# Retimed second-pass routing and shared-expert work beside the attention batches, with the unused tail pages of the expert output cleared

A Trainium2 kernel in Tile, reviewed for correctness before it was run.

## The reference

~~~python
import numpy as np
import jax
import jax.numpy as jnp
def _softmax(x, axis=-1):
    return jax.nn.softmax(x, axis=axis)
def _gelu(x):
    return jax.nn.gelu(x, approximate=True)
def _silu(x):
    return jax.nn.silu(x)
def _sigmoid(x):
    return jax.nn.sigmoid(x)
def _layernorm(x, axis=-1, eps=1e-05):
    m = jnp.mean(x, axis=axis, keepdims=True)
    v = jnp.var(x, axis=axis, keepdims=True)
    return (x - m) / jnp.sqrt(v + eps)
def _scatter_add(tgt, idx, src, axis=0):
    return tgt.at[idx].add(src)
def _segment_sum(src, seg, n):
    return jax.ops.segment_sum(src, seg, n)
kernel_name = 'mk_hybrid_d1_jaxref_r8_6d8276'
def setup_inputs(seed: int=0):
    np.random.seed(seed)
    _w = jnp.asarray
    def _L0_attn_a_setup():
        import jax, jax.numpy as jnp
        import numpy as np
        B, T, C = (8, 128, 256)
        def wkv(time_decay, time_first, k, v):
            w = -jnp.exp(time_decay)
            u = time_first
            b, t, c = k.shape
            k_t = jnp.transpose(k, (1, 0, 2))
            v_t = jnp.transpose(v, (1, 0, 2))
            def step(carry, kv):
                p, q, o = carry
                kt, vt = kv
                no = jnp.maximum(o, u + kt)
                A = jnp.exp(o - no)
                Bc = jnp.exp(u + kt - no)
                y = (A * p + Bc * vt) / (A * q + Bc)
                no2 = jnp.maximum(w + o, kt)
                A2 = jnp.exp(w + o - no2)
                B2 = jnp.exp(kt - no2)
                return ((A2 * p + B2 * vt, A2 * q + B2, no2), y)
            init = (jnp.zeros((b, c), k.dtype), jnp.zeros((b, c), k.dtype), jnp.full((b, c), -1e+38, k.dtype))
            _, y = jax.lax.scan(step, init, (k_t, v_t))
            return jnp.transpose(y, (1, 0, 2))
        key = jax.random.key(seed)
        k1, k2, k3, k4, k5 = jax.random.split(key, 5)
        x = jax.random.normal(k1, (B, T, C), dtype=jnp.float32)
        W_rvk = jax.random.normal(k2, (3 * C, C), dtype=jnp.float32) / np.sqrt(C).astype(np.float32)
        W_out = jax.random.normal(k3, (C, C), dtype=jnp.float32) / np.sqrt(C).astype(np.float32)
        time_decay = jax.random.normal(k4, (C,), dtype=jnp.float32) * 0.1
        time_first = jax.random.normal(k5, (C,), dtype=jnp.float32) * 0.1
        return {'x': x, 'W_rvk': W_rvk, 'W_out': W_out, 'time_decay': time_decay, 'time_first': time_first}
    _L0_attn_a_in = _L0_attn_a_setup()
    def _L0_attn_b_setup():
        import jax, jax.numpy as jnp
        import numpy as np
        B, S, HID, QK, H = (2, 256, 256, 256, 16)
        DK, DV = (QK // H, HID // H)
        EPS = 1e-05
        key = jax.random.key(seed)
        ks = jax.random.split(key, 8)
        sd = 1.0 / np.sqrt(HID)
        inp = {'x': jax.random.normal(ks[0], (B, S, HID), jnp.float32), 'wq': jax.random.normal(ks[1], (HID, QK), jnp.float32) * sd, 'bq': jnp.zeros((QK,), jnp.float32), 'wk': jax.random.normal(ks[2], (HID, QK), jnp.float32) * sd, 'bk': jnp.zeros((QK,), jnp.float32), 'wv': jax.random.normal(ks[3], (HID, HID), jnp.float32) * sd, 'bv': jnp.zeros((HID,), jnp.float32), 'wg': jax.random.normal(ks[4], (HID, HID), jnp.float32) * sd, 'bg': jnp.zeros((HID,), jnp.float32), 'wo': jax.random.normal(ks[5], (HID, HID), jnp.float32) * sd, 'bo': jnp.zeros((HID,), jnp.float32), 'gn_w': jnp.ones((HID,), jnp.float32), 'gn_b': jnp.zeros((HID,), jnp.float32), 'gamma': 1.0 - jnp.exp(jnp.linspace(-np.log(32.0), -np.log(512.0), H)).astype(jnp.float32)}
        return inp
    _L0_attn_b_in = _L0_attn_b_setup()
    def _L0_ffn_setup():
        import jax, jax.numpy as jnp
        import numpy as np
        B, T, D = (2, 128, 256)
        E, F, K = (64, 64, 4)
        S, HS = (2, 64 * 4)
        key = jax.random.key(seed)
        ks = jax.random.split(key, 9)
        s = 0.02
        f32 = jnp.float32
        return {'x': jax.random.normal(ks[0], (B, T, D), f32), 'router_w': jax.random.normal(ks[1], (D, E), f32) * s, 'router_bias': jnp.zeros((E,), f32), 'wg': jax.random.normal(ks[2], (E, D, F), f32) * s, 'wu': jax.random.normal(ks[3], (E, D, F), f32) * s, 'wd': jax.random.normal(ks[4], (E, F, D), f32) * s, 'swg': jax.random.normal(ks[5], (S, D, HS), f32) * s, 'swu': jax.random.normal(ks[6], (S, D, HS), f32) * s, 'swd': jax.random.normal(ks[7], (S, HS, D), f32) * s}
    _L0_ffn_in = _L0_ffn_setup()
    _d = {'L0_attn_a_x': _L0_attn_a_in['x'], 'L0_attn_a_W_rvk': _L0_attn_a_in['W_rvk'], 'L0_attn_a_W_out': _L0_attn_a_in['W_out'], 'L0_attn_a_time_decay': _L0_attn_a_in['time_decay'], 'L0_attn_a_time_first': _L0_attn_a_in['time_first'], 'L0_attn_b_wq': _L0_attn_b_in['wq'], 'L0_attn_b_bq': _L0_attn_b_in['bq'], 'L0_attn_b_wk': _L0_attn_b_in['wk'], 'L0_attn_b_bk': _L0_attn_b_in['bk'], 'L0_attn_b_wv': _L0_attn_b_in['wv'], 'L0_attn_b_bv': _L0_attn_b_in['bv'], 'L0_attn_b_wg': _L0_attn_b_in['wg'], 'L0_attn_b_bg': _L0_attn_b_in['bg'], 'L0_attn_b_wo': _L0_attn_b_in['wo'], 'L0_attn_b_bo': _L0_attn_b_in['bo'], 'L0_attn_b_gn_w': _L0_attn_b_in['gn_w'], 'L0_attn_b_gn_b': _L0_attn_b_in['gn_b'], 'L0_attn_b_gamma': _L0_attn_b_in['gamma'], 'L0_ffn_router_w': _L0_ffn_in['router_w'], 'L0_ffn_router_bias': _L0_ffn_in['router_bias'], 'L0_ffn_wg': _L0_ffn_in['wg'], 'L0_ffn_wu': _L0_ffn_in['wu'], 'L0_ffn_wd': _L0_ffn_in['wd'], 'L0_ffn_swg': _L0_ffn_in['swg'], 'L0_ffn_swu': _L0_ffn_in['swu'], 'L0_ffn_swd': _L0_ffn_in['swd']}
    _x0 = _d['L0_attn_a_x']
    _d['L0_attn_a_x'] = jax.random.normal(jax.random.fold_in(jax.random.key(seed), 1), (4, 1024, 256), dtype=_x0.dtype)
    del _x0
    return _d
def reference(L0_attn_a_x, L0_attn_a_W_rvk, L0_attn_a_W_out, L0_attn_a_time_decay, L0_attn_a_time_first, L0_attn_b_wq, L0_attn_b_bq, L0_attn_b_wk, L0_attn_b_bk, L0_attn_b_wv, L0_attn_b_bv, L0_attn_b_wg, L0_attn_b_bg, L0_attn_b_wo, L0_attn_b_bo, L0_attn_b_gn_w, L0_attn_b_gn_b, L0_attn_b_gamma, L0_ffn_router_w, L0_ffn_router_bias, L0_ffn_wg, L0_ffn_wu, L0_ffn_wd, L0_ffn_swg, L0_ffn_swu, L0_ffn_swd):
    def _L0_attn_a_ref(x, W_rvk, W_out, time_decay, time_first):
        import jax, jax.numpy as jnp
        import numpy as np
        B, T, C = (8, 128, 256)
        def wkv(time_decay, time_first, k, v):
            w = -jnp.exp(time_decay)
            u = time_first
            b, t, c = k.shape
            k_t = jnp.transpose(k, (1, 0, 2))
            v_t = jnp.transpose(v, (1, 0, 2))
            def step(carry, kv):
                p, q, o = carry
                kt, vt = kv
                no = jnp.maximum(o, u + kt)
                A = jnp.exp(o - no)
                Bc = jnp.exp(u + kt - no)
                y = (A * p + Bc * vt) / (A * q + Bc)
                no2 = jnp.maximum(w + o, kt)
                A2 = jnp.exp(w + o - no2)
                B2 = jnp.exp(kt - no2)
                return ((A2 * p + B2 * vt, A2 * q + B2, no2), y)
            init = (jnp.zeros((b, c), k.dtype), jnp.zeros((b, c), k.dtype), jnp.full((b, c), -1e+38, k.dtype))
            _, y = jax.lax.scan(step, init, (k_t, v_t))
            return jnp.transpose(y, (1, 0, 2))
        rvk = jnp.einsum('btc,dc->btd', x, W_rvk)
        r, v, k = jnp.split(rvk, 3, axis=-1)
        y = jax.nn.sigmoid(r) * wkv(time_decay, time_first, k, v)
        return jnp.einsum('btc,dc->btd', y, W_out)
    def _L0_attn_b_ref(x, wq, bq, wk, bk, wv, bv, wg, bg, wo, bo, gn_w, gn_b, gamma):
        import jax, jax.numpy as jnp
        import numpy as np
        B, S, HID, QK, H = (2, 256, 256, 256, 16)
        DK, DV = (QK // H, HID // H)
        EPS = 1e-05
        b, s, hid = x.shape
        h = gamma.shape[0]
        dk = wq.shape[1] // h
        dv = hid // h
        q = (x @ wq + bq).reshape(b, s, h, dk).transpose(0, 2, 1, 3)
        k = (x @ wk + bk).reshape(b, s, h, dk).transpose(0, 2, 1, 3)
        v = (x @ wv + bv).reshape(b, s, h, dv).transpose(0, 2, 1, 3)
        idx = jnp.arange(s)
        diff = idx[:, None] - idx[None, :]
        expn = jnp.maximum(diff, 0).astype(x.dtype)
        dmask = jnp.where(diff >= 0, gamma[:, None, None] ** expn, 0.0)
        scores = jnp.einsum('bhnd,bhmd->bhnm', q, k) * dmask
        ret = jnp.einsum('bhnm,bhmv->bhnv', scores, v)
        mean = ret.mean(axis=(2, 3), keepdims=True)
        var = ((ret - mean) ** 2).mean(axis=(2, 3), keepdims=True)
        norm = (ret - mean) * jax.lax.rsqrt(var + EPS)
        norm = norm * gn_w.reshape(h, dv)[None, :, None, :] + gn_b.reshape(h, dv)[None, :, None, :]
        ro = norm.transpose(0, 2, 1, 3).reshape(b, s, hid)
        gate = jax.nn.silu(x @ wg + bg)
        out = gate * ro @ wo + bo
        return out
    def _L0_ffn_ref(x, router_w, router_bias, wg, wu, wd, swg, swu, swd):
        import jax, jax.numpy as jnp
        import numpy as np
        B, T, D = (2, 128, 256)
        E, F, K = (64, 64, 4)
        S, HS = (2, 64 * 4)
        b, t, d = x.shape
        flat = x.reshape(b * t, d)
        n = flat.shape[0]
        logits = flat @ router_w
        scores = jax.nn.softmax(logits, axis=-1)
        _, topk_idx = jax.lax.top_k(logits + router_bias, K)
        topk_scores = jnp.take_along_axis(scores, topk_idx, axis=-1)
        topk_scores = topk_scores / topk_scores.sum(axis=-1, keepdims=True)
        comb = jnp.zeros((n, E), dtype=flat.dtype).at[jnp.arange(n)[:, None], topk_idx].set(topk_scores)
        g = jax.nn.silu(jnp.einsum('nd,edf->nef', flat, wg))
        u = jnp.einsum('nd,edf->nef', flat, wu)
        routed = jnp.einsum('ne,nef,efd->nd', comb, g * u, wd)
        sg = jax.nn.silu(jnp.einsum('nd,sdh->nsh', flat, swg))
        su = jnp.einsum('nd,sdh->nsh', flat, swu)
        shared = jnp.einsum('nsh,shd->nd', sg * su, swd)
        return (routed + shared).reshape(b, t, d)
    x = L0_attn_a_x
    x = x + _L0_attn_a_ref(_layernorm(x, axis=-1), L0_attn_a_W_rvk, L0_attn_a_W_out, L0_attn_a_time_decay, L0_attn_a_time_first)
    x = x + _L0_ffn_ref(_layernorm(x, axis=-1), L0_ffn_router_w, L0_ffn_router_bias, L0_ffn_wg, L0_ffn_wu, L0_ffn_wd, L0_ffn_swg, L0_ffn_swu, L0_ffn_swd)
    x = x + _L0_attn_b_ref(_layernorm(x, axis=-1), L0_attn_b_wq, L0_attn_b_bq, L0_attn_b_wk, L0_attn_b_bk, L0_attn_b_wv, L0_attn_b_bv, L0_attn_b_wg, L0_attn_b_bg, L0_attn_b_wo, L0_attn_b_bo, L0_attn_b_gn_w, L0_attn_b_gn_b, L0_attn_b_gamma)
    x = x + _L0_ffn_ref(_layernorm(x, axis=-1), L0_ffn_router_w, L0_ffn_router_bias, L0_ffn_wg, L0_ffn_wu, L0_ffn_wd, L0_ffn_swg, L0_ffn_swu, L0_ffn_swd)
    return x
_drawn_inputs = setup_inputs
def setup_inputs(seed=0):
    import zlib
    import numpy as np
    out = dict(_drawn_inputs(seed))
    spreads = {'L0_attn_b_bq': (0.0, 0.1),
     'L0_attn_b_bk': (0.0, 0.1),
     'L0_attn_b_bv': (0.0, 0.1),
     'L0_attn_b_bg': (0.0, 0.1),
     'L0_attn_b_bo': (0.0, 0.1),
     'L0_attn_b_gn_w': (1.0, 0.2),
     'L0_attn_b_gn_b': (0.0, 0.1),
     'L0_ffn_router_bias': (0.0, 0.8)}
    factors = {'L0_attn_a_time_decay': 2.845,
     'L0_attn_a_time_first': 3.613,
     'L0_ffn_router_w': 8.0,
     'L0_ffn_wg': 8.0,
     'L0_ffn_wu': 8.0,
     'L0_ffn_wd': 8.0}
    for name, (base, spread) in spreads.items():
        noise = np.random.default_rng([zlib.crc32(name.encode()), seed]).standard_normal(out[name].shape)
        drawn = base * np.exp(spread * noise) if base else spread * noise
        out[name] = jnp.asarray(drawn.astype(out[name].dtype))
    for name, factor in factors.items():
        out[name] = (out[name] * factor).astype(out[name].dtype)
    return out
~~~

## The kernel before

This version gave wrong values:

~~~text
output 0 (4, 1024, 256): relative error 1.129e-01 (under 2e-2 is asked for); farthest at (2, 130, 217): 17.855310440063477 for -6.6427226066589355
~~~

Parts that the change does not touch are left out, as marked.

~~~python
from contextlib import ExitStack
import numpy as np
import concourse.bass as bass
import concourse.tile as tile
from concourse import mybir
from concourse._compat import with_exitstack
from concourse.masks import make_identity
F32 = mybir.dt.float32
BF16 = mybir.dt.bfloat16
I32 = mybir.dt.int32
U32 = mybir.dt.uint32
AF = mybir.ActivationFunctionType
ALU = mybir.AluOpType
AX = mybir.AxisListType
PSUM = bass.MemoryType.PSUM
DRAM = bass.MemoryType.DRAM
SP = mybir.EngineType.SP
P = 128
D = 256
KC = D // P
SEG = 512
TT = SEG // P
E = 64
F = 64
TOPK = 4
EPS = 1e-5
H = 16
HD = D // H
HPB = P // HD
GR = 32
NG = P // GR
CH = 128
CAP = 60.0
QS = 256
def bc(ap, axis, n):
# ... lines 36 to 38 left out
    return a.to_broadcast(shape)
def track(steps, lo, hi):
    return [(lo + (hi - lo) * n / len(steps), step) for n, step in enumerate(steps)]
def merge(*tracks):
    for _, step in sorted((s for t in tracks for s in t), key=lambda s: s[0]):
        step()
@with_exitstack
def hybrid_kernel(ctx: ExitStack, tc: tile.TileContext, a: dict, out: bass.AP):
    nc = tc.nc
    B, T, _ = a["x"].shape
    N = B * T
    NSEG = N // SEG
    SPB = T // SEG
    NS = a["swd"].shape[0] // P
    NPAGE = (N * TOPK + E * (P - 1)) // P
    NPAIR = (NPAGE + 1) // 2
    MOST = min(NPAIR, (N * TOPK // P + E // 2 + 4) // 2)
    def seg_dram(t, i):
        b, s = divmod(i, SPB)
        return t[b, s * SEG : (s + 1) * SEG, :].rearrange("(t p) d -> p t d", p=P)
    const = ctx.enter_context(tc.tile_pool(name="const", bufs=1))
    dram = ctx.enter_context(tc.tile_pool(name="dram", bufs=1, space=DRAM))
    psum = ctx.enter_context(tc.tile_pool(name="psum", bufs=3, space=PSUM))
    def bank(tag, name, shape=None):
        return psum.tile(shape or [P, SEG], F32, tag=tag, bufs=dict(A=4, B=3, C=1)[tag], name=name)
    ident = const.tile([P, P], F32, name="ident")
    make_identity(nc, ident)
    eps_t = const.tile([P, 1], F32, name="eps_t")
    nc.vector.memset(eps_t, EPS)
    xs = [const.tile([P, TT, D], F32, name=f"x{i}") for i in range(NSEG)]
    nc.sync.dma_start(out=xs[0], in_=seg_dram(a["x"], 0))
    ones = const.tile([P, P], BF16, name="ones")
    nc.vector.memset(ones, 1.0)
    upper = const.tile([P, P], BF16, name="upper")
    nc.gpsimd.affine_select(
        out=upper, in_=ones, compare_op=ALU.is_ge, fill=0.0, base=-1,
        pattern=[[1, P]], channel_multiplier=-1,
    )
    experts_i = const.tile([P, E], I32, name="experts_i")
    nc.gpsimd.iota(experts_i, pattern=[[1, E]], base=0, channel_multiplier=0)
    experts = const.tile([P, E], F32, name="experts")
    nc.vector.tensor_copy(out=experts, in_=experts_i)
    none = const.tile([P, E], F32, name="none")
    nc.vector.memset(none, 0.0)
    none_b = const.tile([P, E], BF16, name="none_b")
    nc.vector.memset(none_b, 0.0)
    first_row = const.tile([P, P], BF16, name="first_row")
    nc.gpsimd.memset(first_row, 0.0)
    nc.gpsimd.memset(first_row[0:1, :], 1.0)
    pages_i = const.tile([P, 2], I32, name="pages_i")
    nc.gpsimd.iota(pages_i, pattern=[[1, 2]], base=0, channel_multiplier=2)
    pages = const.tile([P, 2], F32, name="pages")
    nc.vector.tensor_copy(out=pages, in_=pages_i)
    wr_sb = const.tile([P, KC, E], F32, name="wr_sb")
    rbias = const.tile([P, E], F32, name="rbias")
    WD = KC * 2 * F
    wx = dram.tile([E, P, WD + P], F32, name="wx")
    sent = dram.tile([NPAIR * P, 2, D], F32, name="sent")
    made = dram.tile([NPAIR * P, 2, D], F32, name="made")
    rows_sent = sent.rearrange("r j d -> (r j) d")
    rows_made = made.rearrange("r j d -> (r j) d")
    def pairs_until(i):
        return min(NPAIR, (((i + 1) * SEG * TOPK + E * (P - 1)) // P + 1) // 2)
    PACE, LAG = 2, 7.0
    big = ctx.enter_context(tc.tile_pool(name="big", bufs=1))
    def wide(n, name):
        return big.tile([P, 4 * D], F32, tag=f"wide{n}", name=name)
    def load_router():
        nc.sync.dma_start(out=wr_sb, in_=a["router_w"].rearrange("(k p) f -> p k f", p=P))
        nc.sync.dma_start(out=rbias, in_=a["router_bias"].partition_broadcast(P))
    def load_shared(what, place=wide):
        got = []
        for n, w in enumerate(("swg", "swu", "swd")):
            t = place(n, f"{what}{w}").rearrange("p (k f) -> p k f", f=a[w].shape[1])
            nc.sync.dma_start(out=t, in_=a[w].rearrange("(k p) f -> p k f", p=P))
            got.append(t)
        return got
    def clear_pages(zeros, lo, hi):
        nc.sync.dma_start(
            out=sent[lo * P : hi * P].rearrange("(c p) j d -> p c (j d)", p=P),
            in_=bc(zeros, 1, hi - lo),
        )
    def lay_out_experts():
        for k in range(KC):
            for j, w in enumerate((a["wg"], a["wu"])):
                c = (k * 2 + j) * F
                nc.sync.dma_start(
                    out=wx[:, :, c : c + F],
                    in_=w[k * P : (k + 1) * P, :].rearrange("p (e f) -> e p f", f=F),
                )
        for h in range(2):
            nc.sync.dma_start(
                out=wx[:, h * F : (h + 1) * F, WD:],
                in_=a["wd"][:, h * P : (h + 1) * P].rearrange("(e f) d -> e f d", f=F),
            )
    W, Z = 2 * CH, CH - 1
    tab = dram.tile([P, H, W], F32, name="tab")
    def layernorm(pool, tiles, i, rows=None):
        n = len(tiles)
        mv = pool.tile([P, n, 2], F32, tag="ln_mv", name=f"mv_{i}")
        for t, xt in enumerate(tiles):
            st = pool.tile([P, 6], F32, tag="ln_st", name=f"st_{i}_{t}")
            nc.vector.bn_stats(out=st, in_=xt)
            nc.vector.bn_aggr(out=mv[:, t, :], in_=st)
        rstd = pool.tile([P, n], F32, tag="ln_rstd", name=f"rstd_{i}")
        nc.scalar.activation(out=rstd, in_=mv[:, :, 1], func=AF.Sqrt, bias=eps_t)
        nc.vector.reciprocal(out=rstd, in_=rstd)
        off = pool.tile([P, n], F32, tag="ln_off", name=f"off_{i}")
        nc.vector.scalar_tensor_tensor(
            out=off, in0=mv[:, :, 0], scalar=-1.0, in1=rstd, op0=ALU.mult, op1=ALU.mult
        )
        where, bufs = rows or (pool, 2)
        xn = where.tile([P, n, D], F32, tag="ln_xn", bufs=bufs, name=f"xn_{i}")
        for t, xt in enumerate(tiles):
            nc.scalar.activation(
                out=xn[:, t, :], in_=xt, func=AF.Identity, scale=rstd[:, t : t + 1],
                bias=off[:, t : t + 1],
            )
        return xn
    def transposed(xn, n, xnT, i):
        for k in range(KC):
            tp = bank("B", f"tp_{i}_{k}", [P, n * P])
            for t in range(n):
                nc.tensor.transpose(
                    tp[:, t * P : (t + 1) * P], xn[:, t, k * P : (k + 1) * P], ident
                )
            nc.any.tensor_copy(out=xnT[:, k, :], in_=tp)
    class Ffn:
        def __init__(self, name, pool, keep, deep):
            self.name, self.pool, self.keep = name, pool, keep
            self.deep = deep
            self.xnT, self.pick, self.turned, self.weights = {}, {}, None, None
            self.rows = (pool, 2)
            self.end, self.room = none, None
            self.upto = self.keep.tile([P, NSEG, E], F32, tag="upto", bufs=1, name=f"upto_{name}")
        def route(self, i):
            pool, nm = self.pool, f"{self.name}{i}"
            st = {}
            def norm():
                st["xn"] = layernorm(pool, [xs[i][:, t, :] for t in range(TT)], nm, self.rows)
                self.xnT[i] = self.turned(i)
                transposed(st["xn"], TT, self.xnT[i], nm)
            def logits():
                xnT = self.xnT[i]
# ... lines 183 to 189 left out
                lg = pool.tile([P, TT, E], F32, tag="lg", name=f"lg_{nm}")
                nc.scalar.copy(out=lg, in_=lp)
                st["lg"] = lg
            def pick():
                lg = st["lg"]
                sel = pool.tile([P, TT, E], F32, tag="sel", bufs=1, name=f"sel_{nm}")
                nc.vector.tensor_add(out=sel, in0=lg, in1=bc(rbias, 1, TT))
                m8 = pool.tile([P, TT, 8], F32, tag="m8", name=f"m8_{nm}")
                ix = pool.tile([P, TT, 8], U32, tag="ix", name=f"ix_{nm}")
                for t in range(TT):
                    nc.vector.max(out=m8[:, t, :], in_=sel[:, t, :])
                    nc.vector.max_index(out=ix[:, t, :], in_max=m8[:, t, :], in_values=sel[:, t, :])
                ixf = pool.tile([P, TT, TOPK], F32, tag="ixf", name=f"ixf_{nm}")
                nc.vector.tensor_copy(out=ixf, in_=ix[:, :, :TOPK])
                oh = pool.tile([P, TT, TOPK, E], BF16, tag="oh", bufs=1, name=f"oh_{nm}")
# ... lines 205 to 209 left out
            def rank():
# ... lines 211 to 213 left out
                for k in range(TOPK):
                    for t in range(TT):
                        terms.append((rk[:, t, :], upper, oh[:, t, k, :]))
                        n = TT - t
                        terms.append((rk[:, t + 1 :, :], ones, bc(oh[:, t, k, :], 1, n)))
                room = bc(self.room if i else none_b, 1, TT + 1)
                nc.tensor.matmul(rk, lhsT=first_row, rhs=room, start=True, stop=False)
# ... lines 221 to 223 left out
            def place():
                rk, end = st["rk"], self.end
                total = rk[:, TT, :]
                def small(n, dt=F32):
                    return pool.tile([P, E], dt, tag=f"bk_{n}", bufs=1, name=f"{n}_{nm}")
# ... lines 229 to 242 left out
                nc.vector.scalar_tensor_tensor(
                    out=jump, in0=jump, scalar=float(P), in1=end, op0=ALU.mult, op1=ALU.subtract
                )
                pos, far = (
                    pool.tile([P, TT, E], F32, tag=n, bufs=b, name=f"{n}_{nm}")
# ... lines 248 to 252 left out
                )
                nc.vector.tensor_add(out=far, in0=far, in1=bc(end, 1, TT))
                nc.vector.tensor_add(out=pos, in0=rk[:, :TT, :], in1=far)
                if i + 1 < NSEG:
# ... lines 257 to 262 left out
                    self.end = pool.tile([P, E], F32, tag="bk_end", name=f"end_{nm}")
                    nc.vector.tensor_add(out=self.end, in0=end, in1=more)
                    self.room = pool.tile([P, E], BF16, tag="bk_room", name=f"room_{nm}")
                    with nc.allow_low_precision("whole numbers from -127 to 0"):
# ... lines 267 to 271 left out
            def of_picked(oh, v, what):
                tmp = pool.tile([P, TT, TOPK, E], F32, tag="tmp", bufs=1, name=f"{what}t_{nm}")
                nc.vector.tensor_mul(out=tmp, in0=oh, in1=bc(v, 2, TOPK))
                got = self.keep.tile([P, TT * TOPK], F32, tag=what, name=f"{what}_{nm}")
# ... lines 276 to 279 left out
            def weigh():
                row = of_picked(st["oh"], st["pos"], "row")
                to, sl, pg = (
                    self.keep.tile([P, TT * TOPK], U32, tag=n, bufs=b, name=f"{n}_{nm}")
# ... lines 284 to 303 left out
                mx = pool.tile([P, TT], F32, tag="mx", name=f"mx_{nm}")
                nc.vector.tensor_reduce(out=mx, in_=wv, axis=AX.X, op=ALU.max)
                nc.vector.tensor_sub(out=wv, in0=wv, in1=bc(mx, 2, TOPK))
                nc.scalar.activation(out=w, in_=w, func=AF.Exp)
                sm = pool.tile([P, TT], F32, tag="sm", name=f"sm_{nm}")
# ... lines 309 to 312 left out
            def send(t):
                for k in range(TOPK):
                    c = t * TOPK + k
                    ins = nc.gpsimd.indirect_dma_start(
                        out=rows_sent[: pairs_until(i) * 2 * P, :],
                        out_offset=bass.IndirectOffsetOnAxis(ap=st["to"][:, c : c + 1], axis=0),
                        in_=st["xn"][:, t, :], in_offset=None,
# ... lines 320 to 326 left out
        def shared(self, i):
            nm = f"{self.name}{i}"
            st = {}
            def up(c):
                if c == 0:
                    st["h"] = self.pool.tile([P, NS, SEG], F32, tag="sh", bufs=1, name=f"sh_{nm}")
# ... lines 333 to 357 left out
        def plan(self):
            before = self.pool.tile([P, 2, NSEG * E], F32, tag="tmp", bufs=1, name=f"before_{self.name}")
# ... lines 360 to 363 left out
            taking = self.pool.tile([P, 2], F32, tag="taking", bufs=1, name=f"taking_{self.name}")
            nc.vector.tensor_reduce(out=taking, in_=before, axis=AX.X, op=ALU.add)
            self.used = self.pool.tile([P, 1], I32, tag="used", bufs=1, name=f"used_{self.name}")
            nc.vector.tensor_copy(out=self.used, in_=self.upto[:, NSEG - 1, E - 1 :])
            self.owner = self.pool.tile([P, 2], I32, tag="plan", bufs=1, name=f"owner_{self.name}")
# ... lines 369 to 372 left out
        def rest(self, pool):
            n = nc.values_load(
                self.used[0:1, 0:1], min_val=0, max_val=2 * NPAIR,
                skip_runtime_bounds_check_because="place() counts at most NPAGE pages",
            )
            with tc.If(n > 2 * MOST):
                merge(track(self.routed(pool, MOST, NPAIR), 0, 1))
        def routed(self, pool, lo, hi):
            st = {}
            def load(p):
                nm = f"{self.name}{p}"
                _, got = nc.values_load_multi_w_load_instructions(
                    self.owner[p : p + 1, :], engines=[SP], min_val=0, max_val=E - 1,
                    skip_runtime_bounds_check_because="place() counts at most E - 1 experts",
                )
                x = pool.tile([P, 2, D], F32, tag="rx", bufs=self.deep[0], name=f"rx_{nm}")
                w = pool.tile([P, 2, WD + P], F32, tag="rw", bufs=self.deep[0], name=f"rw_{nm}")
                nc.sync.dma_start(out=x, in_=sent[p * P : (p + 1) * P])
                for j, e in enumerate(got):
                    nc.sync.dma_start(
# ... lines 393 to 395 left out
            def up(p):
# ... lines 397 to 403 left out
                xT = pool.tile([P, KC, 2, P], F32, tag="rxT", bufs=2, name=f"rxT_{nm}")
                nc.vector.tensor_copy(out=xT, in_=tp)
                s["xT"] = xT
            def mid(p):
# ... lines 408 to 415 left out
                act = pool.tile([P, 2, P], F32, tag="rs", bufs=2, name=f"rs_{nm}")
                nc.scalar.activation(out=act[F:], in_=gu[:F], func=AF.Silu)
                h = pool.tile([P, 2, P], F32, tag="rh", bufs=2, name=f"rh_{nm}")
# ... lines 419 to 421 left out
            def down(p):
                nm, s = f"{self.name}{p}", st.pop(p)
                y = pool.tile([P, 2, D], F32, tag="ry", bufs=self.deep[1], name=f"ry_{nm}")
                for c in range(2):
                    r = slice(c * F, (c + 1) * F)
                    yp = bank("B", f"rp_{nm}_{c}", [P, 2, P])
                    for j in range(2):
                        nc.tensor.matmul(
                            yp[:, j, :], lhsT=s["h"][r, j, :], rhs=s["w"][r, j, WD:],
                            start=True, stop=True,
                        )
                    copy = nc.vector.tensor_copy if c and p < pairs_until(0) else nc.scalar.copy
                    copy(out=y[:, :, c * P : (c + 1) * P], in_=yp)
                nc.scalar.dma_start(out=made[p * P : (p + 1) * P], in_=y)
            def step(p):
                if p < hi:
                    load(p)
                for d, f in ((2, up), (3, mid), (4, down)):
                    if lo <= p - d < hi:
                        f(p - d)
            return [lambda p=p: step(p) for p in range(lo, hi + 4)]
        def gather(self, i, pool):
            nm, s = f"{self.name}{i}", self.pick[i]
            late = pairs_until(i) > MOST
            ready = [NPAIR if late else min(MOST, pairs_until(i) + PACE * t) for t in range(TT)]
            got = {}
            def fetch(t):
                y = pool.tile([P, TOPK, D], F32, tag="gy", bufs=self.deep[2], name=f"gy_{nm}_{t}")
                for k in range(TOPK):
                    c = t * TOPK + k
                    nc.gpsimd.indirect_dma_start(
                        out=y[:, k, :], out_offset=None,
                        in_=rows_made[: ready[t] * 2 * P, :],
                        in_offset=bass.IndirectOffsetOnAxis(ap=s["to"][:, c : c + 1], axis=0),
                    )
                got[t] = y
            def add(t):
                for k in range(TOPK):
                    c = t * TOPK + k
                    tc.keep_in_program_order(nc.vector.scalar_tensor_tensor(
                        out=xs[i][:, t, :], in0=got[t][:, k, :], scalar=s["w"][:, c : c + 1],
                        in1=xs[i][:, t, :], op0=ALU.mult, op1=ALU.add,
                    ))
            return [lambda t=t: fetch(t) for t in range(TT)], [lambda t=t: add(t) for t in range(TT)]
        def gathers(self, pool, last=NSEG):
            out, behind = [], MOST + 4
            for i in range(last):
                at = pairs_until(i) + 3.5
                if pairs_until(i) > MOST:
                    at, behind = behind, behind + PACE * TT
                fetch, add = self.gather(i, pool)
                out += [track(fetch, at, at + PACE * TT), track(add, at + LAG, at + LAG + PACE * TT)]
            return out
    def stage_1(ctx: ExitStack, ffn, pf):
        pa = ctx.enter_context(tc.tile_pool(name="pa", bufs=1))
        rvk = pa.tile([P, KC, 3 * D], F32, name="rvk")
        wout = pa.tile([P, KC, D], F32, name="wout")
        w_t = pa.tile([P, KC], F32, name="w_t")
        u_t = pa.tile([P, KC], F32, name="u_t")
        nc.sync.dma_start(out=rvk, in_=a["W_rvk"].rearrange("(k p) d -> p k d", p=P))
        nc.sync.dma_start(out=w_t, in_=a["time_decay"])
        nc.sync.dma_start(out=u_t, in_=a["time_first"])
        nc.sync.dma_start(out=wout, in_=a["W_out"].rearrange("(k p) d -> p k d", p=P))
        load_router()
        ffn.weights = load_shared("f1_")
        nc.sync.dma_start(out=xs[1], in_=seg_dram(a["x"], 1))
        zeros = pa.tile([P, 2 * D], F32, name="zeros")
        nc.vector.memset(zeros, 0.0)
        done = 0
        for i in range(NSEG):
            if i > 1:
                nc.sync.dma_start(out=xs[i], in_=seg_dram(a["x"], i))
            clear_pages(zeros, done, pairs_until(i))
            done = pairs_until(i)
        w_neg = pa.tile([P, KC], F32, name="w_neg")
        nc.scalar.activation(out=w_neg, in_=w_t, func=AF.Exp)
        nc.vector.tensor_scalar_mul(out=w_t, in0=w_neg, scalar1=-1.0)
        u_cap, cap = pa.tile([P, KC], F32, name="u_cap"), pa.tile([P, 1], F32, name="cap")
        nc.vector.tensor_scalar(
            out=u_cap, in0=u_t, scalar1=-1.0, scalar2=CAP, op0=ALU.mult, op1=ALU.add
        )
        nc.vector.memset(cap, CAP)
        carry = {}
        def wkv(i):
            st = {}
            def norm():
                xn = layernorm(pf, [xs[i][:, t, :] for t in range(TT)], f"a{i}")
                st["xnT"] = pa.tile([P, KC, SEG], F32, tag="xnTa", bufs=2, name=f"xnT_a{i}")
                transposed(xn, TT, st["xnT"], f"a{i}")
            def project(hf, what):
                ps = bank("A", f"rvk_{i}_{hf}_{what}")
                lo = what * D + hf * P
                for k in range(KC):
                    nc.tensor.matmul(
                        ps, lhsT=rvk[:, k, lo : lo + P], rhs=st["xnT"][:, k, :],
                        start=(k == 0), stop=(k == KC - 1),
                    )
                return ps
            def work(tag, hf, width=SEG, bufs=2):
                return pa.tile([P, width], F32, tag=tag, bufs=bufs, name=f"{tag}_{i}_{hf}")
            def inputs(hf):
                r, v, k = work("r", hf, bufs=3), work("v", hf, bufs=3), work("k", hf)
                nc.scalar.copy(out=k, in_=project(hf, 2))
                nc.scalar.copy(out=v, in_=project(hf, 1))
                nc.scalar.activation(out=r, in_=project(hf, 0), func=AF.Sigmoid)
                st[hf] = dict(r=r, v=v, k=k)
            def start(t, hf, n, first):
                if i % SPB == 0:
                    nc.vector.memset(t[:, 0:1], first)
                else:
                    nc.vector.tensor_copy(out=t[:, 0:1], in_=carry[hf][n][:, SEG:])
                carry.setdefault(hf, {})[n] = t
            def weights(hf):
                s = st[hf]
                k = s["k"]
                o = work("o", hf, SEG + 1, bufs=3)
                start(o, hf, "o", -1e38)
                nc.vector.tensor_tensor_scan(
                    out=o[:, 1:], data0=w_t[:, hf : hf + 1].to_broadcast([P, SEG]), data1=k,
                    initial=o[:, 0:1], op0=ALU.add, op1=ALU.max,
                )
                nc.vector.tensor_sub(out=k, in0=k, in1=o[:, :SEG])
                a2, b2, c = (work(n, hf) for n in ("a2", "b2", "c"))
                nc.scalar.activation(out=a2, in_=k, func=AF.Relu, bias=w_neg[:, hf : hf + 1])
                nc.scalar.activation(
                    out=b2, in_=k, func=AF.Relu, scale=-1.0, bias=w_t[:, hf : hf + 1]
                )
                nc.scalar.activation(
                    out=c, in_=k, func=AF.Relu, scale=-1.0, bias=u_cap[:, hf : hf + 1]
                )
                nc.scalar.activation(out=a2, in_=a2, func=AF.Exp, scale=-1.0)
                nc.scalar.activation(out=b2, in_=b2, func=AF.Exp, scale=-1.0)
                nc.scalar.activation(out=c, in_=c, func=AF.Exp, scale=-1.0, bias=cap)
                s.update(a2=a2, b2=b2, c=c)
            def sums(hf):
                s = st[hf]
                v, a2, b2, c = (s[n] for n in ("v", "a2", "b2", "c"))
                p, q = (work(n, hf, SEG + 1, bufs=3) for n in "pq")
                start(q, hf, "q", 0.0)
# ... lines 561 to 568 left out
                y = pa.tile([P, SEG], F32, tag=f"y{hf}", bufs=2, name=f"y_{i}_{hf}")
# ... lines 570 to 589 left out
        g16 = const.tile([H, 1], F32, name="g16")
        nc.sync.dma_start(out=g16, in_=a["gamma"])
        pw16 = pf.tile([H, W], F32, tag="lg", name="pw16")
# ... lines 593 to 605 left out
        for i in range(NSEG):
            norm, inputs, weights, sums, output = wkv(i)
            at = 2 * i
            tracks.append([(at - 2.9, norm)])
            for hf in range(KC):
                tracks.append([
                    (at + hf - 2 + 0.1 * n, lambda f=f, hf=hf: f(hf))
                    for n, f in ((0, inputs), (10, weights), (20, sums))
                ])
            tracks.append(track([lambda f=output, h=h: f(h) for h in range(TT // 2)], at + 1.6, at + 1.7))
            choose, send = ffn.route(i)
            tracks.append(track(choose, at + 1.8, at + 3.3))
            tracks.append(track(send, at + 3.3, at + 3.4))
            if i + 1 < NSEG:
                behind = max(0, i - NSEG + 4)
                tracks.append(track(ffn.shared(i), at + 2.2 + 2 * behind, at + 4.2 + 2 * behind))
        merge(*tracks)
        ffn.plan()
    def stage_2(ctx: ExitStack):
        pb = ctx.enter_context(tc.tile_pool(name="pb", bufs=1))
        pw = ctx.enter_context(tc.tile_pool(name="pw", bufs=2))
        NQ = T // QS
        CPQ = QS // CH
# ... lines 629 to 632 left out
        cols = {n: pb.tile([P, KC], F32, name=f"b_{n}") for n in ("bq", "bk", "bg", "gn_w", "gn_b")}
        for n, t in cols.items():
            nc.sync.dma_start(out=t, in_=a[n])
        bv_bc = pb.tile([P, D], F32, name="bv_bc")
        bo_3 = pb.tile([3, D], F32, name="bo_3")
        nc.sync.dma_start(out=bv_bc, in_=a["bv"].partition_broadcast(P))
        nc.sync.dma_start(out=bo_3, in_=a["bo"].partition_broadcast(3))
        bo_rows = pb.tile([3, D], BF16, name="bo_rows")
        part = pw.tile([3, D], BF16, tag="bo_part", bufs=1, name="bo_part")
        sums = pw.tile([3, D], F32, tag="bo_sums", bufs=1, name="bo_sums")
# ... lines 643 to 652 left out
        decay = pb.tile([P, H, CH], F32, name="decay")
# ... lines 654 to 657 left out
        qdec = pb.tile([P, KC, CH], F32, name="qdec")
# ... lines 659 to 666 left out
        hmask = pb.tile([P, HPB], F32, name="hmask")
# ... lines 668 to 676 left out
        odd = pb.tile([P, 2], F32, name="odd")
# ... lines 678 to 680 left out
        bq2 = pb.tile([P, KC, 2], F32, name="bq2")
        nc.vector.tensor_mul(out=bq2, in0=bc(cols["bq"], 2, 2), in1=bc(odd, 1, KC))
        stay = pb.tile([P, KC, P], F32, name="stay")
# ... lines 684 to 687 left out
        v_wide = [pb.tile([P, H // 2, 2, GR], F32, name=f"v_wide{n}") for n in range(2)]
# ... lines 689 to 695 left out
        hmean = pb.tile([P, HPB, HD], F32, name="hmean")
        nc.vector.tensor_scalar_mul(out=hmean, in0=bc(hmask, 2, HD), scalar1=1.0 / HD)
        def xtile(b, t):
            i, t = divmod(b * (T // P) + t, TT)
            return xs[i][:, t, :]
        def normed(b, s, what):
            xnT = pw.tile([P, KC, QS], F32, tag="xnTb", bufs=1, name=f"xnT_{what}{b}_{s}")
# ... lines 703 to 719 left out
        def batch(b):
            retT = pb.tile([P, KC, T], F32, tag="retT", name=f"retT_{b}")
            gT = pb.tile([P, KC, T], F32, tag="gT", name=f"gT_{b}")
            seg, ch, S = {}, {}, {}
            def enter(j):
                s, jj = divmod(j, CPQ)
                nm = f"{b}_{j}"
                if jj == 0:
                    xnT = normed(b, s, "b")
                    kT = pw.tile([P, KC, QS], F32, tag="kT", bufs=1, name=f"kT_{nm}")
                    qx = pw.tile([P, KC, CPQ, 2, CH], F32, tag="qx", bufs=1, name=f"qx_{nm}")
                    qs = pw.tile([P, KC, CPQ, CH], F32, tag="qs", name=f"qs_{nm}")
# ... lines 732 to 766 left out
                kd = pw.tile([P, H, HD], F32, tag="kd", name=f"kd_{nm}")
# ... lines 768 to 772 left out
                new = pw.tile([P, KC, P], F32, tag="S", name=f"S_{nm}")
# ... lines 774 to 800 left out
            def decayed(j, g):
                pm = pw.tile([P, KC, 2, CH], F32, tag="pm", bufs=5, name=f"pm_{b}_{j}_{g}")
# ... lines 803 to 833 left out
            def stats():
                FM = 512
                mv = pw.tile([P, KC, 2], F32, tag="gmv", name=f"gmv_{b}")
                for k in range(KC):
                    st = pw.tile([P, T // FM, 6], F32, tag="gst", name=f"gst_{b}_{k}")
# ... lines 839 to 842 left out
                mean = pw.tile([P, KC], F32, tag="gmean", name=f"gmean_{b}")
                dev = pw.tile([P, KC], F32, tag="gdev", name=f"gdev_{b}")
                scale = pw.tile([P, KC], F32, tag="gscale", name=f"gscale_{b}")
# ... lines 846 to 857 left out
                nc.vector.tensor_sub(out=mean, in0=cols["gn_b"], in1=mean)
                state.update(shift=mean, scale=scale)
            def output(s):
                shift, scale = state["shift"], state["scale"]
                c = slice(s * QS, (s + 1) * QS)
                for k in range(KC):
                    nc.scalar.activation(
                        out=retT[:, k, c], in_=retT[:, k, c], func=AF.Identity,
                        scale=scale[:, k : k + 1], bias=shift[:, k : k + 1],
                    )
                nc.vector.tensor_mul(out=gT[:, :, c], in0=retT[:, :, c], in1=gT[:, :, c])
                for t in range(s * CPQ, (s + 1) * CPQ):
                    op = bank("C", f"op_{b}_{t}", [P, D])
                    nc.tensor.matmul(op, lhsT=ones[:3, :], rhs=bo_rows, start=True, stop=False)
                    for k in range(KC):
                        nc.tensor.matmul(
                            op, lhsT=gT[:, k, t * P : (t + 1) * P], rhs=wo[:, k, :],
                            start=False, stop=(k == KC - 1),
                        )
                    xt = xtile(b, t)
                    nc.vector.tensor_add(out=xt, in0=op, in1=xt)
            return (
                [lambda j=j, g=g: part(j, g) for j in range(T // CH + 1) for g in range(NG)]
                + [stats]
                + [lambda s=s: output(s) for s in range(NQ)]
            )
        return batch
    keep = ctx.enter_context(tc.tile_pool(name="keep", bufs=NSEG))
    pf = ctx.enter_context(tc.tile_pool(name="pf", bufs=2))
    f1 = Ffn("f1_", pf, keep, (4, 2, 4))
    f2 = Ffn("f2_", pf, keep, (6, 4, 6))
    def right(name):
        return tc.tile_pool(name=name, bufs=2, side="right", reuse_waits="tile")
    LAST = NSEG - 1
    BATCH = 24
    FIRST = pairs_until(0) + 14
    with ExitStack() as held:
        with right("turned1") as pt, ExitStack() as inner:
            f1.turned = lambda i: pt.tile([P, KC, SEG], F32, tag="xnT", bufs=3, name=f"xnT_f1_{i}")
            with ExitStack() as own:
                stage_1(own, f1, pf)
            pr = inner.enter_context(right("pr1"))
            pg = held.enter_context(tc.tile_pool(name="pg", bufs=2))
            batch = stage_2(held)
            batches = []
            for b in range(B):
                at = FIRST + b * BATCH
                batches += track(batch(b), at, at + BATCH)
            end = MOST + 4
            steps, gathers = track(f1.routed(pr, 0, MOST), 0, end), f1.gathers(pg)
            merge(
                steps,
                track(f1.shared(LAST), 0.5, 30),
                *([s for s in t if s[0] < end] for t in gathers),
                [s for s in batches if s[0] < end],
            )
            f1.rest(pr)
        with right("turned") as pt:
            f2.turned = lambda i: pt.tile([P, KC, SEG], F32, tag="xnT", bufs=5, name=f"xnT_f2_{i}")
            f2.rows = (pt, 3)
            f2.weights = load_shared(
                "f2_", lambda n, name: pt.tile([P, 4 * D], F32, tag=f"w{n}", bufs=1, name=name)
            )
            beside = []
            ROUTE = BATCH / 3
            for i in range(NSEG - SPB):
                at = end + i * ROUTE
                choose, send = f2.route(i)
                beside.append(track(choose + send, at, at + ROUTE))
                if i < 2 * SPB:
                    beside.append(track(f2.shared(i), at + 1.5 * ROUTE, at + 3.5 * ROUTE))
            merge(
                *([s for s in t if s[0] >= end] for t in gathers),
                [s for s in batches if s[0] >= end],
                *beside,
            )
            held.close()
            last = []
            for n, i in enumerate(range(NSEG - SPB, NSEG)):
                choose, send = f2.route(i)
                last.append(track(choose + send, n, n + 1))
            fill = []
            for i in range(2 * SPB, 3 * SPB):
                fill += f2.shared(i)
            merge(*last, track(fill, 0.2, SPB + 0.5))
            f2.plan()
            with tc.tile_pool(name="pr2", bufs=2, reuse_waits="tile") as pr:
                side = []
                for i in range(3 * SPB, NSEG):
                    side += f2.shared(i)
                gathers = f2.gathers(pr)
                for i in range(NSEG):
                    store = lambda i=i: nc.sync.dma_start(out=seg_dram(out, i), in_=xs[i])
                    gathers.append([(gathers[2 * i + 1][-1][0] + 0.1, store)])
                merge(
                    track(f2.routed(pr, 0, MOST), 0, end), track(side, 0.5, MOST),
                    *([s for s in t if s[0] < end] for t in gathers),
                )
                f2.rest(pr)
                merge(*([s for s in t if s[0] >= end] for t in gathers))
def _columns(v):
    return np.ascontiguousarray(v.reshape(-1, P).T)
def _layout(i):
    A, Bn, F = "L0_attn_a_", "L0_attn_b_", "L0_ffn_"
    def flat(w):
        return np.ascontiguousarray(w.transpose(1, 0, 2).reshape(w.shape[1], -1))
    return {
        "x": i[A + "x"],
        "W_rvk": np.ascontiguousarray(i[A + "W_rvk"].T),
        "W_out": np.ascontiguousarray(i[A + "W_out"].T),
        "time_decay": _columns(i[A + "time_decay"]),
        "time_first": _columns(i[A + "time_first"]),
        "wq": i[Bn + "wq"],
        "wk": i[Bn + "wk"],
        "wv": i[Bn + "wv"],
        "wg_b": i[Bn + "wg"],
        "wo": i[Bn + "wo"],
        "bq": _columns(i[Bn + "bq"]),
        "bk": _columns(i[Bn + "bk"]),
        "bg": _columns(i[Bn + "bg"]),
        "gn_w": _columns(i[Bn + "gn_w"]),
        "gn_b": _columns(i[Bn + "gn_b"]),
        "bv": i[Bn + "bv"],
        "bo": i[Bn + "bo"],
        "gamma": i[Bn + "gamma"].reshape(-1, 1),
        "router_w": i[F + "router_w"],
        "router_bias": i[F + "router_bias"],
        "wg": flat(i[F + "wg"]),
        "wu": flat(i[F + "wu"]),
        "wd": i[F + "wd"].reshape(-1, D),
        "swg": flat(i[F + "swg"]),
        "swu": flat(i[F + "swu"]),
        "swd": i[F + "swd"].reshape(-1, D),
    }
def kernel(**inputs):
# ... lines 993 to 996 left out
    for name, v in _layout({k: np.asarray(v) for k, v in inputs.items()}).items():
        v = np.ascontiguousarray(v)
        arrays[f"in_{name}_dram"] = v
        args[name] = nc.dram_tensor(
# ... lines 1001 to 1003 left out
    out = nc.dram_tensor("out_0_dram", shape, F32, kind="ExternalOutput").ap()
# ... lines 1005 to 1009 left out
~~~

## The change

The second FFN's routing of a segment should start only after the attention batch that updates that segment has written its output. Each batch holds `SPB` segments, so `ROUTE` becomes `BATCH / SPB`, and a segment's start is computed from the end of its own batch. The shared-expert work is rescaled to the longer routing interval so that it still fills gaps beside attention. `clear_pages` now takes its target, so the pages of `made` that only the rarely taken branch fills also hold zeros.

~~~diff
--- before.py
+++ after.py
@@ -112,11 +112,11 @@
             t = place(n, f"{what}{w}").rearrange("p (k f) -> p k f", f=a[w].shape[1])
             nc.sync.dma_start(out=t, in_=a[w].rearrange("(k p) f -> p k f", p=P))
             got.append(t)
         return got
-    def clear_pages(zeros, lo, hi):
+    def clear_pages(rows, zeros, lo, hi):
         nc.sync.dma_start(
-            out=sent[lo * P : hi * P].rearrange("(c p) j d -> p c (j d)", p=P),
+            out=rows[lo * P : hi * P].rearrange("(c p) j d -> p c (j d)", p=P),
             in_=bc(zeros, 1, hi - lo),
         )
     def lay_out_experts():
         for k in range(KC):
@@ -490,10 +490,12 @@
         done = 0
         for i in range(NSEG):
             if i > 1:
                 nc.sync.dma_start(out=xs[i], in_=seg_dram(a["x"], i))
-            clear_pages(zeros, done, pairs_until(i))
+            clear_pages(sent, zeros, done, pairs_until(i))
             done = pairs_until(i)
+        if MOST < NPAIR:
+            clear_pages(made, zeros, MOST, NPAIR)
         w_neg = pa.tile([P, KC], F32, name="w_neg")
         nc.scalar.activation(out=w_neg, in_=w_t, func=AF.Exp)
         nc.vector.tensor_scalar_mul(out=w_t, in0=w_neg, scalar1=-1.0)
         u_cap, cap = pa.tile([P, KC], F32, name="u_cap"), pa.tile([P, 1], F32, name="cap")
@@ -918,15 +920,16 @@
             f2.weights = load_shared(
                 "f2_", lambda n, name: pt.tile([P, 4 * D], F32, tag=f"w{n}", bufs=1, name=name)
             )
             beside = []
-            ROUTE = BATCH / 3
+            ROUTE = BATCH / SPB
             for i in range(NSEG - SPB):
-                at = end + i * ROUTE
+                b, s = divmod(i, SPB)
+                at = max(end, FIRST + (b + 1) * BATCH) + s * ROUTE
                 choose, send = f2.route(i)
                 beside.append(track(choose + send, at, at + ROUTE))
                 if i < 2 * SPB:
-                    beside.append(track(f2.shared(i), at + 1.5 * ROUTE, at + 3.5 * ROUTE))
+                    beside.append(track(f2.shared(i), at + 1.2 * ROUTE, at + 2.8 * ROUTE))
             merge(
                 *([s for s in t if s[0] >= end] for t in gathers),
                 [s for s in batches if s[0] >= end],
                 *beside,
~~~

## The check

The check is the build for the chip, then a run in the instruction-level simulator with its race detector on. The run must end, and the outputs must be finite and agree with the reference within bounds. The ways it can end:

A. it passes
B. a data race: two accesses to the same memory (SBUF, PSUM or DRAM) that nothing orders, a PSUM bank conflict among them
C. a semaphore race: a wait that different increments can meet, or an increment or clear that is not ordered with a wait and can change what the wait sees
D. deadlock or hang: instructions wait on each other for ever, whether the build finds the cycle, the simulator stops, or the run times out
E. NaN or inf turns up in an output or on the way
F. wrong values: finite, but they differ from the reference by more than the check allows
G. a read of memory that was never written or still holds another tile's data, or an access out of bounds
H. the build refuses the kernel: no space, an operand or instruction that the hardware rules do not allow, or a check of the builder such as low-precision accumulation
I. the chip stops the program with an error

## The review, before the run

**Numbers.** NSEG = 8, SPB = 2, NPAIR = 96, MOST = 82, `end` = 86, `pairs_until(0)` = 40, FIRST = 54, BATCH = 24. Batches run at 54–78, 78–102, 102–126 and 126–150.

**The old error.** `ROUTE` was 8, so route(4) began at 118. Batch 2 has 41 steps, and its four `output` steps fall at about 123.7–125.4. Route(4) normalised `xs[4]` too early, which fits the worst element at (2, 130). The new starts are 86, 98, 102, 114, 126 and 138. Each is at or after the end of its own batch, so this cause is gone.

**Gathers of the first FFN.** The adds into `xs[4]` and `xs[5]` are emitted by 96.5, and those into `xs[7]` by about 107. Batches 2 and 3 start at 102 and 126. Safe.

**Clearing `made`.** The target view is [128, 14, 512] and the broadcast of `zeros` matches it. Tile sees this write, the later writes from `down` and the gathers as accesses to one DRAM tile, so it orders them. Safe.

**Overlapping routes.** Route(1) spans 98–110 and route(2) spans 102–114. With six choose steps and four sends, each step takes 1.2.
- `place` of 1 is at 102.8 and `rank` of 2 at 105.6, so `self.room` and `self.end` advance in order.
- `weigh` of 1 is at 104.0 and `pick` of 2 at 104.4, so the single `oh` slot is handed over cleanly.
- `ln_xn` has three slots for at most two live tiles.

**`xnT`, five slots.** Tile 5 is written at 138 and needs the slot of tile 0. The last read of tile 0, in shared(0), is emitted before 119.6. Safe.

**Shared experts: the place that deserves the least trust.** The spans come from `track(f2.shared(i), at + 1.2 * ROUTE, at + 2.8 * ROUTE)`:
- shared(0): 100.4–119.6
- shared(1): 112.4–131.6
- shared(2): 116.4–135.6
- shared(3): 128.4–147.6

Starts used to be 8 apart with length 16, so the ups of one segment met only the downs of the one before. Now `max(end, ...)` pushes batch 0's segments late, and shared(1) and shared(2) start only 4 apart with length 19.2.

The hidden tile has one slot: `tag="sh", bufs=1`. Most of the body is left out; four ups (NS = 4) and four downs (TT = 4) are assumed, at 2.4 per step. The emission order is then up(1,0) 112.4, up(1,1) 114.8, **up(2,0) 116.4**, up(1,2) 117.2, **up(2,1) 118.8**, up(1,3) 119.6, up(2,2) 121.2, and down(1,0) 122.0.

The first write of `sh` for segment 2 must wait until segment 1's `sh` is released, after down(1,3) at 129.2. Until then up(2,0) and up(2,1) cannot finish, and they keep what they hold. Each needs a gate bank and an up bank. All 8 PSUM banks are already divided as A = 4, B = 3, C = 1.

- If both products use "A" and Silu writes into `sh`, up(2,0) and up(2,1) hold all four A banks.
- If Silu goes through a scratch tile with `pf`'s default of two slots, they hold both slots.

Slots of one tag are granted in code order, so up(1,3) waits behind them. The cycle is: up(1,3) needs a slot held by up(2,·); that needs `sh` of segment 2; that needs down(1,·); that needs up(1,3). Reordering other ready work cannot break it.

With the products split over A and B, up(1,3) fits. But up(2,2) then takes the third B bank, and attention work queued behind it could still close a loop. Many small down steps, or a deeper scratch tag, would let it through.

**Other risks.** SBUF use is unchanged and no new dtype or operand form appears. Numerics are as before.

Chances: A 17, B 2, C 1, D 70, E 1, F 5, G 2, H 2, I 0.

Forecast: D

## The result

The version deadlocked.

~~~text
DeadlockException: Deadlock detected!
Tile sh_f2_2_10097 (needed by I-10104, InstActivation from kernel.py::342) is waiting for a slot of tag 'sh' of pool 'pf' (bufs=1); all of that tag's slots are held by sh_f2_1_9856.
Tile g_f2_1_3_10320 (needed by I-10322, InstMatmult from kernel.py::337) is waiting for a slot of tag 'A' of pool 'psum' (bufs=4); all of that tag's slots are held by g_f2_2_0_10098, g_f2_2_1_10253, u_f2_2_0_10099, u_f2_2_1_10254.
Tile gT_3_3218 (needed by I-10509, InstActivation from kernel.py::711) is waiting for a slot of tag 'gT' of pool 'pb' (bufs=1); all of that tag's slots are held by gT_2_3216.
Tile op_2_6_10449 (needed by I-10450, InstMatmult from kernel.py::873) is waiting for a slot of tag 'C' of pool 'psum' (bufs=1); all of that tag's slots are held by o_f2_1_0_10436.
Tile q_3_2_1_10769 (needed by I-10770, InstMatmult from kernel.py::717) is waiting for a slot of tag 'B' of pool 'psum' (bufs=3); all of that tag's slots are held by g_3_0_0_10506, g_3_0_1_10510, q_3_2_0_10763.
Tile qx_3_2_10761 (needed by I-10766, InstActivation from kernel.py::737) is waiting for a slot of tag 'qx' of pool 'pw' (bufs=1); all of that tag's slots are held by qx_3_0_10484.
If the tiles on a line above must be live at the same time, raise bufs= for their tag or give some of them another tag.
  line 1008, in kernel: with tile.TileContext(nc) as tc:
~~~

## The repair

A later version passed the same check. Against the failing version:

~~~diff
--- before.py
+++ after.py
@@ -922,19 +922,19 @@
             )
             beside = []
             ROUTE = BATCH / SPB
             for i in range(NSEG - SPB):
                 b, s = divmod(i, SPB)
                 at = max(end, FIRST + (b + 1) * BATCH) + s * ROUTE
                 choose, send = f2.route(i)
                 beside.append(track(choose + send, at, at + ROUTE))
                 if i < 2 * SPB:
-                    beside.append(track(f2.shared(i), at + 1.2 * ROUTE, at + 2.8 * ROUTE))
+                    beside.append(track(f2.shared(i), at + ROUTE, at + 1.8 * ROUTE))
             merge(
                 *([s for s in t if s[0] >= end] for t in gathers),
                 [s for s in batches if s[0] >= end],
                 *beside,
             )
             held.close()
             last = []
             for n, i in enumerate(range(NSEG - SPB, NSEG)):
                 choose, send = f2.route(i)
~~~

## Why

**The lines.** Two lines set the schedule: `at = max(end, FIRST + (b + 1) * BATCH) + s * ROUTE` and `track(f2.shared(i), at + 1.2 * ROUTE, at + 2.8 * ROUTE)`. With `ROUTE` = 12, `at` is 86, 98, 102 and 114 for segments 0 to 3. The `max` pushes batch 0's segments late, so segments 1 and 2 lie only 4 apart, while each span is 19.2 long. Segment 1 runs from 112.4 and segment 2 from 116.4. Both need the hidden tile tagged `"sh", bufs=1`, and their gate and up products share tag A, which has four banks.

**Step length.** The body of `shared` is left out, but the printed numbers fit four up steps and two down steps, 3.2 apart. The tile `o_f2_1_0_10436` falls just before `op_2_6_10449`. In the schedule, batch 2's last two output steps are at 124.83 and 125.41. A first down step at 112.4 + 19.2·4/6 = 125.2 lands between them. This count is inferred.

**Order in the code.** The tile numbers rise in this same order:
- 112.4: the first up of segment 1 makes `sh_f2_1_9856`.
- 116.4: the first up of segment 2 makes `sh_f2_2_10097`, `g_f2_2_0_10098` and `u_f2_2_0_10099`.
- 119.6: the second up of segment 2 makes `g_f2_2_1_10253` and `u_f2_2_1_10254`.
- 122.0: the last up of segment 1 makes `g_f2_1_3_10320`.
- 125.2: the first down of segment 1.

**The cycle.** Segment 2's matmuls need no hidden tile, so they fill their banks. The activation I-10104 must then write `sh_f2_2`, whose only slot the earlier `sh_f2_1` holds. Two such steps occupy all four A banks. `g_f2_1_3` comes later in the code and finds no bank. Without it segment 1's hidden tile is never complete, its downs cannot finish, and `sh_f2_1` is never released.

**The other lines of the message** read as consequences. `o_f2_1_0` cannot finish and keeps the one C bank, so the later `op_2_6` waits. `gT_2` is still to be read by that output, so `gT_3` waits. The B and `qx` waits belong to batch 3 behind it. The links inside omitted lines are inferred.

**The repair.** The span becomes `at + ROUTE` to `at + 1.8 * ROUTE`, which is 9.6 long with steps of 1.6. Segment 1's ups are at 110.0, 111.6, 113.2 and 114.8. Segment 2's are at 114.0, 115.6 and later. Only one up of segment 2 now precedes segment 1's last up, so it holds two A banks and leaves two. Segment 1 completes, its downs run and `sh` is freed. This breaks the cycle itself and relaxes no check. The overlap is not gone, however: on this count the margin is one step.

On this count the shorter length does the work: with starts 4 apart and six steps, segment 2's second up falls before segment 1's last up when the span is longer than 12. Moving the start from 1.2 to 1.0 shifts all four segments alike and does not change their order among themselves. Whether the shift matters against attention work is not settled. The clearing of `made` and the change of `ROUTE` to `BATCH / SPB` stay in the passing version; the new `ROUTE` enters the arithmetic, the clearing does not.

The message also offers more slots. A second `sh` slot would let segment 2 drain its banks; that is not run, and whether space allows it is not shown.

## On a chip

The deadlock is found while the kernel is being built, so no program reaches the chip. The Trainium skill's "Debugging Trainium Hangs" lists an unsatisfiable set of dependencies or semaphore waits as a cause of hangs, so the same cycle in an emitted program would be expected to hang; that is not run.

## The review in hindsight

The forecast was right, and the mechanism was the one named. The deciding step compared the two spans under the new `max(end, ...)`: "shared(1) and shared(2) start only 4 apart with length 19.2". The review then laid both segments' steps out in emission order against `sh` with `bufs=1`. Of its branches, the first fits the message, which shows the four A banks held and an activation, its function not printed, waiting for `sh`: "If both products use "A" and Silu writes into `sh`, up(2,0) and up(2,1) hold all four A banks."

One assumption was off, though it was marked as one and rested on omitted lines: "four downs (TT = 4) are assumed, at 2.4 per step". The tile numbers fit two downs at 3.2 per step. The order of the ups that matter is the same either way, so the conclusion stood.

## What to carry to other kernels

When work is retimed by a formula with a `max` or a clamp, compute every start: the gaps may become uneven, so compare the smallest gap with the length of the spans first. Where successive trips share a one-slot tile, list in code order what a later trip takes before it first writes that tile, here PSUM banks. If the later trip comes first in code order and takes the whole of a tag that the earlier trip still needs before it can free the shared tile, the build can deadlock. After a fix by timing, count the remaining margin, because a narrower overlap is still an overlap.
